# A change to a kernel

A Trainium2 kernel in raw Bass. Each change is traced through the code before it is run; then its result is given, and at the end why.

## The inputs

The reference program's inputs, by name, type and shape:

~~~text
x: float32 [2, 512, 512]
ctx_1024: float32 [2, 8192, 512]
mask_SxS2_bk0: bool [512, 8192]
L0_xattn_Wq: float32 [512, 512]
L0_xattn_bq: float32 [512]
L0_xattn_Wk: float32 [512, 512]
L0_xattn_bk: float32 [512]
L0_xattn_Wv: float32 [512, 512]
L0_xattn_bv: float32 [512]
L0_attn_W_dq: float32 [512, 128]
L0_attn_W_uq: float32 [128, 512]
L0_attn_W_dkv: float32 [512, 128]
L0_attn_W_uk: float32 [128, 512]
L0_attn_W_uv: float32 [128, 512]
L0_attn_W_o: float32 [512, 512]
L0_ffn_sim_matrix: float32 [512, 16]
L0_ffn_gates: float32 [16]
L0_ffn_q_proj: float32 [16, 512, 128]
L0_ffn_k_proj: float32 [16, 512, 128]
L0_ffn_v_proj: float32 [16, 512, 128]
L0_ffn_o_proj: float32 [16, 128, 512]
~~~

## The kernel

This version passes the check below. Parts that the changes do not touch are left out, as marked.

~~~python
from contextlib import ExitStack
import concourse.bass as bass
from concourse import mybir
F32 = mybir.dt.float32
F32R = mybir.dt.float32r
I32 = mybir.dt.int32
U8 = mybir.dt.uint8
ALU = mybir.AluOpType
ACT = mybir.ActivationFunctionType
AX = mybir.AxisListType
P = 128
B, S, D = 2, 512, 512
KEYS = 8192
NT = B * S // P
QT = S // P
DC = D // P
KB = 512
NB = KEYS // KB
# ... lines 19 to 21 left out
E, H = 16, 128
EPS = 1e-5
BIG = 1e30
LOWEST = -3e38
XSCALE = float(D) ** -0.5
class Mem:
    def __init__(self, nc, ctx, used=None):
        self.nc, self.ctx, self.used = nc, ctx, used
    def sb(self, name, shape, dt=F32):
        return self.ctx.enter_context(self.nc.sbuf_tensor(name, shape, dt))
    def sem(self, name):
        if self.used is None:
            return self.ctx.enter_context(self.nc.semaphore(name))
        self.used.append(self.nc.alloc_semaphore(name=name))
        return self.used[-1]
# ... lines 37 to 50 left out
def cross_attention(nc, T, io):
    with ExitStack() as ctx:
        m = Mem(nc, ctx, T["front_sems"])
        ps, x, ident, acc = T["ps"], T["x"], T["ident"], T["acc"]
# ... lines 55 to 71 left out
        bias = m.sb("mask_bias", [P, QT, KB])
# ... lines 73 to 75 left out
        rmax = m.sb("rmax", [P, NT])
        shift, corr, rsum = (m.sb(n, [P, NT, NB + 1]) for n in ("shift", "corr", "rsum"))
# ... lines 78 to 94 left out
        pool_step, dve_step = m.sem("a_pool_step"), m.sem("a_dve_step")
# ... lines 96 to 105 left out
        turned = [m.sem(f"ctx_turned{s}") for s in range(B)]
        split = [m.sem(f"ctx_split{s}") for s in range(B)]
# ... lines 108 to 111 left out
        p_ready, corr_ready = m.sem("p_ready"), m.sem("corr_ready")
        pt_ready, pthi_ready, ptlo_ready = m.sem("pt_ready"), m.sem("pt_hi_ready"), m.sem("pt_lo_ready")
        pv_ready, acc_done, l_step = m.sem("pv_ready"), m.sem("acc_done"), m.sem("l_step")
        SCORE, PT, PV, TURN = 0, 2, 4, 6
# ... lines 116 to 134 left out
        def tile(t):
            return slice(t * P, (t + 1) * P)
        with nc.Block() as block:
            @block.sync
            def _(sp):
                for s in range(B):
                    sp.sem_inc(ctx_in[s], 16)
                sp.sem_inc(mblk_in, 16)
                for i, n in enumerate(("bq", "bk")):
                    sp.dma_start(brow[i * DC:(i + 1) * DC], io[n].rearrange("(c p) -> c p", p=P)).then_inc(b_in, 16)
                xs = io["x"].rearrange("b (t p) d -> b p t d", p=P)
                for i, n in enumerate(("Wq", "Wk")):
                    sp.dma_start(wraw[:, i], io[n].rearrange("(c p) e -> p c e", p=P)).then_inc(w_in[i], 16)
                for b in range(B):
                    sp.dma_start(x[:, b * QT:(b + 1) * QT], xs[b]).then_inc(x_in[b], 16)
                for t in range(QT):
                    sp.dma_start(mask_rows[t], io["mask"].rearrange("(t p) k -> t p k", p=P)[t]).then_inc(mask_in[t], 16)
                sp.dma_start(T["latent"][:, 0:DC], io["Wv"].rearrange("(c p) e -> p c e", p=P)).then_inc(wv_in, 16)
                sp.dma_start(bv[:], io["bv"].rearrange("(a d) -> a d", a=1).to_broadcast([P, D])).then_inc(bv_in, 16)
                context = io["ctx"].rearrange("s (b k p) d -> s b p k d", k=KC, p=P)
                masks = io["mask"].rearrange("(t p) (b k) -> b p t k", p=P, k=KB)
                def load(r):
                    b = sp.value_load(live[0:1, bass.ds(r, 1)], min_val=0, max_val=NB - 1)
                    first = isinstance(r, int) and r == 0
                    for s in range(B):
                        if not first:
                            sp.wait_ge(turned[s], r * DC + DC)
                            apart(sp, T["waited"])
                            sp.wait_ge(split[s], r * 2 + 2)
                            apart(sp, T["waited"])
                        sp.dma_start(raw[:, s], context[s, b]).then_inc(ctx_in[s], 16)
                        if s == 0:
                            if not first:
                                sp.wait_ge(bias_ready, r * QT)
                                apart(sp, T["waited"])
                            sp.dma_start(mask[:], masks[b]).then_inc(mblk_in, 16)
                count = blocks(sp)
                load(0)
                load(1)
                sp.wait_ge(wv_split, 1 + DC)
                for i, n in enumerate(("dq", "dkv")):
                    sp.dma_start(T["dqkv"][:, i], io[n].rearrange("(c p) e -> p c e", p=P)).then_inc(T["weights_in"], 16)
                for n in ("uq", "uk", "uv"):
                    sp.dma_start(T[n][:], io[n]).then_inc(T["weights_in"], 16)
                taken(sp, count, load)
                for done in (*ctx_in, mblk_in):
                    sp.wait_ge(done, count * 16 + 32)
                    apart(sp, T["waited"])
            @block.gpsimd
            def _(pool):
# ... lines 185 to 225 left out
                def step(r):
                    first = isinstance(r, int)
# ... lines 228 to 252 left out
            def _(pe):
# ... lines 254 to 296 left out
                def query(i):
                    half, j = divmod(i, DC)
# ... lines 299 to 381 left out
                def step(r):
                    first = isinstance(r, int)
# ... lines 384 to 416 left out
            def _(act):
# ... lines 418 to 434 left out
                def query_hi(i):
                    half, j = divmod(i, DC)
                    act.wait_ge(g_ready, i + 1)
                    act.activation(ghi[:, j, half * 512:half * 512 + 512], ps[:, GB + i % 2], ACT.Identity,
                                   bias=wgcol[:, j:j + 1], scale=1.0).then_inc(g_hi, 1)
# ... lines 440 to 464 left out
                def probs(r, u):
                    act.wait_ge(shift_ready, r * NT + u + 1)
                    act.activation(p[:, u % 2], p[:, u % 2], ACT.Exp, bias=shift[:, u, bass.ds(r, 1)], scale=1.0,
                                   accum_out=rsum[:, u, bass.ds(r, 1)]).then_inc(p_ready, 1)
                    act.activation(corr[:, u, bass.ds(r, 1)], shift[:, u, bass.ds(r - 1, 1)], ACT.Exp,
                                   bias=shift[:, u, bass.ds(r, 1)], scale=-1.0).then_inc(corr_ready, 1)
# ... lines 471 to 474 left out
                def step(r):
                    first = isinstance(r, int)
# ... lines 477 to 494 left out
            def _(dve):
# ... lines 496 to 549 left out
                def query_lo(i):
                    half, j = divmod(i, DC)
# ... lines 552 to 622 left out
                def row_max(r, u):
# ... lines 624 to 628 left out
                    dve.tensor_tensor_reduce(out=p[:, u % 2], in0=ps[:, SCORE + u % 2], in1=bias[:, u % QT],
                                             scale=1.0, scalar=LOWEST, op0=ALU.add, op1=ALU.max,
                                             accum_out=rmax[:, u:u + 1]).then_inc(score_read, 1)
# ... lines 632 to 638 left out
                def accumulate(r, u):
# ... lines 640 to 643 left out
                    dve.scalar_tensor_tensor(out=acc[:, u % NT], in0=acc[:, u % NT], scalar=corr[:, u % NT, bass.ds(back, 1)],
                                             in1=ps[:, PV + u % 2], op0=ALU.mult, op1=ALU.add).then_inc(acc_done, 1)
                def constants():
                    dve.wait_ge(c_turned, 1)
                    step_(dve.tensor_reduce(c[:], ps[:, PV + 1, 0:2 * NT].rearrange("p (t a) -> p t a", a=2), AX.X, ALU.add))
                    dve.tensor_scalar(c[:], c[:], bb[:, 0:1], XSCALE, ALU.add, ALU.mult).then_inc(c_read, 1)
                def step(r):
                    first = isinstance(r, int)
                    for u in range(NT):
# ... lines 653 to 655 left out
                        if first and u == 1:
                            constants()
                        if u >= 1 or not first:
                            probs_lo(r, u - 1)
                        if u >= 2 or not first:
# ... lines 661 to 666 left out
                dve.wait_ge(state_set, 3)
                taken(dve, count, step)
                probs_lo(count + 1, -1)
                accumulate(count + 1, -2)
# ... lines 671 to 677 stand in the diff
    UNITS = [(b, g) for b in range(B) for g in range(3)]
    PARTS = (((0, 0, 0),), ((1, 512, 0),), ((3, 896, 0), (2, 1024, P)))
    SPAN = ((0, 512), (512, 384), (896, 384))
    COLUMN = {kt: at for part in PARTS for kt, at, _ in part}
    NU = len(UNITS)
    RING, XRING = 3, 3
    LOADS = 3 * 16
    NS = NH // 2 * B
    Q3 = 3 * H
# ... lines 687 to 692 left out
    GROUPS = [(which, c, half) for c in range(DC) for half in range(2) for which in range(2)]
# ... lines 694 to 699 left out
    with ExitStack() as ctx:
        m = Mem(nc, ctx)
        ps, x, ident, acc = T["ps"], T["x"], T["ident"], T["acc"]
        seen, lsum, linv, scale = (m.sb(n, [P, NT]) for n in ("seen", "lsum", "linv", "scale"))
# ... lines 704 to 716 left out
        with ExitStack() as in_heads:
            g = Mem(nc, in_heads)
            tri, closed_r, ident_r = g.sb("tri", [P, S]), g.sb("closed", [P, P], F32R), g.sb("ident_twice", [P, 2, P], F32R)
            rmax, sums_all, inv_all = g.sb("head_max", [P, 2, NT]), g.sb("head_sums", [P, P]), g.sb("head_sums_inv", [P, P])
# ... lines 721 to 723 left out
        qkT = m.sb("head_qkT", [P, 4, DC, B * S], F32R)
        oThi, oTlo = qkT[:, 0], qkT[:, 1]
        xnhi, xnlo = qkT[:, 2], qkT[:, 3]
        with ExitStack() as in_heads:
# ... lines 728 to 737 left out
            pT = [g.sb(f"head_probsT{i}", [P, B, 1280])[:] for i in range(RING - 1)]
            mrow = [[g.sb(f"max_row_{h}{j}", [NT, P], F32R) for h in ("hi", "lo")] for j in range(2)]
        T["ohi"], T["olo"] = m.sb("O_hi", [P, E, D], F32R), m.sb("O_lo", [P, E, D], F32R)
# ... lines 741 to 751 left out
        dve_step, pool_step = m.sem("c_dve_step"), m.sem("c_pool_step")
        a_turned, a_hi, a_lo, v_ready, x_ready = (m.sem(n) for n in ("a_turned", "a_hi", "a_lo", "wv_ready", "x1_ready"))
# ... lines 754 to 765 left out
        unit_ready, p_ready = m.sem("unit_ready"), m.sem("hp_ready")
        pv_ready, o_copied, l_copied, o_split = m.sem("hpv_ready"), m.sem("ho_copied"), m.sem("hl_copied"), m.sem("o_split")
# ... lines 768 to 775 left out
        turned, hi_ready, lo_ready = m.sem("xn3_turned"), m.sem("xn3_hi"), m.sem("xn3_lo")
# ... lines 777 to 780 left out
        raw_in = [m.sem(f"expert_in{j}") for j in range(2)]
        split = [m.sem(f"expert_split{j}") for j in range(2)]
        y_ready, y_added = m.sem("y_ready"), m.sem("y_added")
        A_TURN, AV, X_TURN, LAT = 0, 2, 4, 6
# ... lines 785 to 790 stand in the diff
            return slice(t * P, (t + 1) * P)
        def rows_(a):
            return a.unsqueeze(2).to_broadcast([P, NT, E])
        def cols_(a):
            return a.unsqueeze(1).to_broadcast([P, NT, E])
        with nc.Block() as block:
            @block.sync
            def _(sp):
                def load(h):
                    c, j = divmod(h, HC)
                    sp.wait_ge(qk_lo, (c + 1) * PER)
                    if h >= HC:
                        sp.wait_ge(unit_ready, (h - HC + 1) * NU)
                    at = slice(j * DK, (j + 1) * DK)
                    for i, src in enumerate((qkT[at, 0:4:2, c], qkT[at, 0:4:3, c], qkT[at, 1:3, c])):
                        sp.dma_start(qk3[j][i * DK:(i + 1) * DK].bitcast(F32), src.bitcast(F32)).then_inc(qk_in[j], 16)
                for j in range(2):
                    sp.sem_inc(split[j], 4)
                sp.dma_start(sim[:], io["sim"].rearrange("(c p) e -> p c e", p=P)).then_inc(g_in, 16)
                sp.dma_start(gates[:], io["gates"].rearrange("(a e) -> a e", a=1).to_broadcast([P, E])).then_inc(g_in, 16)
                sp.wait_ge(a_turned, NT)
                sp.dma_start(wraw, io["Wo"].rearrange("(c p) e -> p c e", p=P)).then_inc(wo_in, 16)
                def spread(c):
                    sp.wait_ge(inv_ready, c + 1)
                    if c >= 1:
                        sp.wait_ge(o_split, B * c)
                    at = slice(c * HC * NT, (c + 1) * HC * NT)
                    sp.dma_start(inv_rows[at], inv_all[at]).then_inc(inv_out, 16)
                    sp.wait_ge(inv_out, 16 * (c + 1))
                    for j in range(HC):
                        h = c * HC + j
                        row = inv_rows[h * NT:(h + 1) * NT].rearrange("(a t) r -> a (t r)", a=1)
                        sp.dma_start(oT[j * DK:(j + 1) * DK, SPREAD_IN[c]], row.to_broadcast([DK, B * S])).then_inc(spread_in, 16)
                for h in range(NH):
                    load(h)
                    if h in (10, 14):
                        spread((h - 10) // 4)
                spread(2)
                sp.wait_ge(pv_ready, NS)
                qkv = [io[n].rearrange("e (c p) h -> e p c h", p=P) for n in ("qp", "kp", "vp")]
                with sp.Fori(1, E // 2 + 1) as r:
                    for j in range(2):
                        e = r * 2 + (j - 2)
                        sp.wait_ge(split[j], r * 4)
                        apart(sp, T["waited"])
                        for n in range(3):
                            sp.dma_start(raw[j][:, :, n], qkv[n][e]).then_inc(raw_in[j], 16)
# ... lines 838 to 843 stand in the diff
                def max_rows(h):
                    j = h % HC
                    pool.wait_ge(max_lo, h + 1)
# ... lines 847 to 850 left out
                for n, n_ in enumerate(("uq", "uk", "uv")):
                    pool.tensor_copy(lhi_w[n], T[n_]).then_inc(w_split, 1)
                    pool.wait_ge(w_split, 2 * n + 1)
                    pool.tensor_tensor(llo_w[n], T[n_], lhi_w[n].bitcast(F32), ALU.subtract).then_inc(w_split, 1)
                pool.memset(eps[:], EPS).then_inc(eps_set, 1)
                link(pool.memset(tri[:], 0.0))
                pool.affine_select(out=tri[:, S - P:S], in_=tri[:, S - P:S], compare_op=ALU.is_ge, fill=-BIG, base=0,
                                   pattern=[[-1, P]], channel_multiplier=1).then_inc(tri_set, 1)
                pool.wait_ge(tri_set, 1)
                pool.tensor_copy(closed_r[:], tri[:, S - P:S]).then_inc(tri_set, 1)
                pool.tensor_copy(ident_r[:], ident[:].unsqueeze(1).to_broadcast([P, 2, P])).then_inc(tri_set, 1)
                pool.iota(rev_i[:], pattern=[[-1, E]], base=E, channel_multiplier=0).then_inc(rev_set, 1)
# ... lines 863 to 865 left out
                pool.tensor_tensor(simsq[:], sim[:], sim[:], ALU.mult).then_inc(simsq_ready, 1)
                pool.tensor_copy(simh[:, :, 0], sim[:]).then_inc(sim_split, 1)
                pool.wait_ge(sim_split, 1)
                pool.tensor_tensor(simh[:, :, 1], sim[:], simh[:, :, 0].bitcast(F32), ALU.subtract).then_inc(sim_split, 1)
# ... lines 870 to 874 left out
                def sums(s):
                    pair, b = divmod(s, B)
# ... lines 877 to 882 left out
                def normalise(c, b):
# ... lines 884 to 887 left out
                    pool.tensor_tensor(oTlo[:, c, side(b)], oT[:, c, side(b)], oThi[:, c, side(b)].bitcast(F32),
                                       ALU.subtract).then_inc(o_split, 1)
# ... lines 890 to 899 left out
                with pool.Fori(1, E // 2 + 1) as r:
                    for j in range(2):
# ... lines 902 to 905 left out
                        pool.wait_ge(y_added, r * U + (j * NT - NT))
                        apart(pool, T["waited"])
                        raw_j = raw[j][:].rearrange("p c n h -> p c (n h)")
                        pool.tensor_copy(whi[j], raw_j).then_inc(split[j], 1)
                        pool.wait_ge(split[j], r * 4 + 1)
                        pool.tensor_tensor(wlo[j], raw_j, whi[j].bitcast(F32), ALU.subtract).then_inc(split[j], 1)
                        pool.tensor_copy(T["ohi"][:, bass.ds(e, 1)], oraw[:].unsqueeze(1)).then_inc(split[j], 1)
# ... lines 913 to 918 stand in the diff
                def turn_acc(t):
                    if t >= 2:
                        pe.wait_ge(a_lo, t - 1)
                    for d in range(DC):
                        ins = pe.transpose(ps[:, A_TURN + t % 2, d * P:(d + 1) * P], acc[:, t, d * P:(d + 1) * P], ident[:])
                    ins.then_inc(a_turned, 1)
                def attended(t):
                    pe.wait_ge(a_lo, t + 1)
                    if t >= 2:
                        pe.wait_ge(x_ready, t - 1)
# ... lines 929 to 942 left out
                def latent(i):
                    half, which = divmod(i, 2)
                    pe.wait_ge(x_copied, (half + 1) * QT)
# ... lines 946 to 952 left out
                def group(n):
                    which, c, half = GROUPS[n]
# ... lines 955 to 984 left out
                def unit(h, u):
                    j, (b, g) = h % HC, UNITS[u]
                    if u == 0:
                        pe.wait_ge(max_in[j], (h // HC + 1) * 32)
                    n = h * NU + u
                    if n >= 3:
                        pe.wait_ge(p_ready, n - 2)
                    for kt, _, col in PARTS[g]:
                        wide, k0 = S - kt * P, b * S + kt * P
                        pe.matmul(ps[:, UNIT + g, col:col + wide], qk3[j][:, 1, k0:k0 + P], qk3[j][:, 0, k0:k0 + wide],
                                  start=col == 0, stop=False, skip_group_check=True)
                    n = len(PARTS[g])
                    pe.matmul(ps[:, UNIT + g, 0:n * P], closed_r[:], ident_r[:, 0:n].rearrange("p n q -> p (n q)"), start=False,
                              stop=True, skip_group_check=True).then_inc(unit_ready, 1)
# ... lines 999 to 1045 left out
                for k in range(NH + 2):
                    def rows(*ts):
# ... lines 1048 to 1104 left out
                def expert(r, n):
                    j, t = divmod(n, NT)
                    if t == 0:
                        pe.wait_ge(split[j], r * 4 + 2)
                    pe.wait_ge(y_added, r * U + (n + 1 - NT))
                    i = 0
                    for d in range(DC):
                        for a, b in ((xnhi, whi), (xnlo, whi), (xnhi, wlo)):
                            ins = pe.matmul(ps[:, YBANK[t], 0:Q3], a[:, d, tile(t)], b[j][:, d], start=i == 0,
                                            stop=i == 3 * DC - 1)
                            i += 1
                    ins.then_inc(y_ready, 1)
# ... lines 1117 to 1143 left out
                expert(1, 1)
# ... lines 1145 to 1147 left out
                expert(1, 2)
# ... lines 1149 to 1152 left out
                expert(1, 3)
# ... lines 1154 to 1160 left out
                pe.wait_ge(lo_ready, NT)
                expert(1, 4)
                expert(1, 5)
                expert(1, 6)
# ... lines 1165 to 1173 stand in the diff
                    act.wait_ge(a_turned, t + 1)
                    if t >= 2:
                        act.wait_ge(v_ready, t - 1)
                    act.copy(aThi[:, t % 2], ps[:, A_TURN + t % 2].rearrange("p (c r) -> p c r", c=DC)).then_inc(a_hi, 1)
                def columns(t):
                    act.wait_ge(x_turned, t + 1)
                    act.copy(xnT[:, :, t * P:(t + 1) * P], ps[:, X_TURN + t % 2].rearrange("p (c r) -> p c r", c=DC)).then_inc(x_copied, 1)
                def latent_hi(i):
                    half, which = divmod(i, 2)
                    act.wait_ge(l_ready, i + 1)
                    act.copy(lhi[:, which, side(half)], ps[:, LAT + i % 2]).then_inc(lhi_ready, 1)
                def group_hi(n):
                    which, c, half = GROUPS[n]
                    act.wait_ge(qk_ready, n + 1)
                    act.copy(qkT[:, 2 * which, c, side(half)], ps[:, GBANK[n]]).then_inc(qk_hi, 1)
                def val_copy(t):
                    act.wait_ge(val_ready, t + 1)
                    act.copy(v[:, t], ps[:, LAT + t % 2]).then_inc(val_copied, 1)
                def max_high(h):
# ... lines 1193 to 1195 left out
                    act.activation(mrow[h % 2][0][:], ps[0:NT, TURN, 0:P], ACT.Copy, scale=-1.0).then_inc(max_hi, 1)
                def probs(h, u):
                    b, g = UNITS[u]
                    at, n = SPAN[g]
                    act.wait_ge(unit_ready, h * NU + u + 1)
# ... lines 1201 to 1203 left out
                def outputs(s):
                    pair, b = divmod(s, B)
# ... lines 1206 to 1210 left out
                def late_high(s):
                    pair, b = divmod(s, B)
# ... lines 1213 to 1215 left out
                def sums(s):
                    pair = s // B
# ... lines 1218 to 1276 left out
                act.copy(colsq[:], ps[:, COLSQ, 0:E]).then_inc(colsq_copied, 1)
# ... lines 1278 to 1287 left out
                act.wait_ge(colsq_copied, 2)
                act.activation(norm_e, colsq[:], ACT.Sqrt).then_inc(norm_ready, 1)
                act.wait_ge(sq_ready, NT)
                act.activation(norm_n, rowsq, ACT.Sqrt).then_inc(norm_ready, 1)
# ... lines 1292 to 1297 stand in the diff
                link(dve.tensor_scalar(seen[:], T["m_run"][:], -0.5 * BIG, None, ALU.is_gt))
                link(dve.tensor_tensor(lsum[:], T["l_run"][:], seen[:], ALU.mult))
                link(dve.reciprocal(linv[:], lsum[:]))
                link(dve.tensor_tensor(scale[:], linv[:], seen[:], ALU.mult))
                def acc_lo(t):
                    dve.wait_ge(a_hi, t + 1)
                    dve.tensor_tensor(aTlo[:, t % 2], ps[:, A_TURN + t % 2].rearrange("p (c r) -> p c r", c=DC),
                                      aThi[:, t % 2].bitcast(F32), ALU.subtract).then_inc(a_lo, 1)
                def add(t):
                    dve.wait_ge(v_ready, t + 1)
                    dve.scalar_tensor_tensor(out=x[:, t], in0=ps[:, AV + t % 2], scalar=scale[:, t:t + 1], in1=x[:, t],
                                             op0=ALU.mult, op1=ALU.add).then_inc(x_ready, 1)
                    dve.wait_ge(x_ready, t + 1)
                    link(dve.bn_stats(stats[:, t, :], x[:, t, :]))
                    link(dve.bn_aggr(mv[:, t, :], stats[:, t, :]))
                    dve.tensor_scalar(varp[:, t:t + 1], mv[:, t, 1:2], EPS, None, ALU.add).then_inc(var_ready, 1)
                def normed(t):
                    dve.wait_ge(std_ready, t + 1)
                    link(dve.reciprocal(rstd[:, t:t + 1], std[:, t:t + 1]))
                    if t >= XRING:
                        dve.wait_ge(x_turned, t - XRING + 1)
                    dve.tensor_scalar(xn[:, t % XRING], x[:, t], mv[:, t, 0:1], rstd[:, t:t + 1], ALU.subtract,
                                      ALU.mult).then_inc(xn_ready, 1)
                def latent_lo(i):
                    half, which = divmod(i, 2)
# ... lines 1323 to 1325 left out
                def group_lo(n):
                    which, c, half = GROUPS[n]
# ... lines 1328 to 1330 left out
                def row_max(h, t):
# ... lines 1332 to 1335 left out
                    dve.tensor_tensor_reduce(out=ps[:, ROW + t % 2, 0:n], in0=ps[:, ROW + t % 2, 0:n], in1=tri[:, S - n:S],
                                             scale=1.0, scalar=LOWEST, op0=ALU.add, op1=ALU.max,
                                             accum_out=rmax[:, h % 2, t:t + 1]).then_inc(row_read, 1)
# ... lines 1339 to 1372 left out
                def late(s):
                    pair, b = divmod(s, B)
# ... lines 1375 to 1436 left out
                link(dve.tensor_tensor(sel1, sel1, rows_(idle), ALU.mult))
# ... lines 1438 to 1440 left out
                link(dve.tensor_scalar(on, on, BIG, -BIG, ALU.mult, ALU.add))
                link(dve.tensor_tensor(g_on, g_on, on, ALU.add))
                link(dve.tensor_reduce(gmax, g_on, AX.X, ALU.max))
                dve.tensor_tensor(key, g_on, rows_(gmax), ALU.subtract).then_inc(x_asked, 1)
                dve.wait_ge(x_exp, 1)
                link(dve.tensor_reduce(gsum, ex, AX.X, ALU.add))
                link(dve.reciprocal(ginv, gsum))
                link(dve.tensor_tensor(w[:], ex, rows_(ginv), ALU.mult))
                def add_expert(r, n):
                    j, t = divmod(n, NT)
                    dve.wait_ge(y_added, r * U + (n + 1 - NT))
                    dve.wait_ge(y_ready, r * U + (n + 1))
                    dve.scalar_tensor_tensor(out=y[:, t], in0=ps[:, YBANK[t], 0:Q3], scalar=w[:, t, bass.ds(r * 2 + (j - 2), 1)],
                                             in1=y[:, t], op0=ALU.mult, op1=ALU.add).then_inc(y_added, 1)
                for t in range(NT):
                    dve.wait_ge(y_ready, U + t + 1)
# ... lines 1457 to 1654 stand in the diff
        T = {"ps": ctx.enter_context(nc.psum_tensor("ps", [P, 8, 512], F32))}
        T["x"] = m.sb("x", [P, NT, D])
        T["ident"] = m.sb("ident", [P, P])
        T["ones"] = m.sb("ones", [P, P])
# ... lines 1659 to 1663 left out
        T["w"], T["y"] = m.sb("w", [P, NT, E]), T["acc"][:, :, 0:3 * H]
        with ExitStack() as late:
            m = Mem(nc, late)
            T["m_run"], T["l_run"] = m.sb("m_run", [P, NT]), m.sb("l_run", [P, NT])
            with ExitStack() as until_experts:
                T["latent"] = Mem(nc, until_experts).sb("latent_weights", [P, 5, D])
            with ExitStack() as until_experts:
                T["latent_lo"] = Mem(nc, until_experts).sb("latent_weights_lo", [P, 5, D], F32R)
            T["raw1"], T["oraw"] = m.sb("expert_raw1", [P, DC, 3, H]), m.sb("expert_out_raw", [P, D])
            T["gate_words"] = m.sb("gate_words", [P, D])
            T["dqkv"] = T["latent"][:, 0:2].rearrange("p i (c e) -> p i c e", e=DCQ)
            T["uq"], T["uk"], T["uv"] = (T["latent"][:, 2 + i] for i in range(3))
# ... lines 1676 to 1683 stand in the diff
        "sim": "L0_ffn_sim_matrix", "gates": "L0_ffn_gates", "qp": "L0_ffn_q_proj", "kp": "L0_ffn_k_proj",
        "vp": "L0_ffn_v_proj", "op": "L0_ffn_o_proj"}
def kernel(**inputs):
    import numpy as _np
# ... lines 1688 to 1691 left out
    arrays, io = {}, {}
    for name, key in _INS.items():
# ... lines 1694 to 1696 left out
        io[name] = nc.dram_tensor(f"in_{name}_dram", a.shape, dt, kind="ExternalInput").ap()
    out = nc.dram_tensor("out_dram", (B, S, D), _mybir.dt.from_np(_np.dtype("float32")), kind="ExternalOutput").ap()
    program(nc, io, out)
    r = _run(nc, [arrays], core_ids=[0])
    return r.results[0]["out_dram"]
~~~

## The check

Each version is built for the chip and then run in the instruction-level simulator with its race detector on. The run must end, and the outputs must be finite and agree with the reference within bounds. A version can fail by a data race, a semaphore race, a deadlock, NaN or inf, wrong values, a read of memory that it has not written, or a refusal by the build. The simulator fills memory that was never written with NaN and refuses most reads of bytes that still belong to an earlier tile.

## Change 1, to the kernel above

~~~diff
--- before.py
+++ after.py
@@ -671,7 +671,191 @@
                 accumulate(count + 1, -1)
                 dve.wait_ge(shift_ready, count * NT + NT)
                 dve.tensor_tensor(m_run[:].unsqueeze(2), c[:].unsqueeze(2), shift[:, :, bass.ds(count, 1)], ALU.subtract)
-def attention_and_experts(nc, T, io):
+def expert_attention(m, T, y_added, split, out):
+    SC = float(H) ** -0.5
+    ASIDE = 4
+    NA = E // ASIDE
+    ROUNDS = NT + 3
+    ps, x, ident, w, y = T["ps"], T["x"], T["ident"], T["w"], T["y"]
+    qkT, p, pT, rmax, nb, rsum, rinv, o, ohi, olo, aside, aside_sum = T["attention"]
+    dve_step = m.sem("g_dve_step")
+    qk_turned, qk_copied = m.sem("qk_turned"), m.sem("qk_copied")
+    s_ready, r_ready, nb_ready, p_ready = m.sem("ys_ready"), m.sem("yr_ready"), m.sem("ynb_ready"), m.sem("yp_ready")
+    pt_ready, pt_copied, pv_ready, o_ready = m.sem("ypt_ready"), m.sem("ypt_copied"), m.sem("ypv_ready"), m.sem("yo_ready")
+    o_turned, o_hi, o_lo = m.sem("yo_turned"), m.sem("yo_hi"), m.sem("yo_lo")
+    unit_ready, added, set_aside, aside_added = (m.sem(n) for n in ("o_unit_ready", "unit_added", "set_aside", "aside_added"))
+    x_ready, stored = m.sem("x3_ready"), m.sem("stored")
+    SCORE, TURN, PT, PV, UNIT = 0, 2, 3, 4, 5
+    QK = ((5, 4), (5, 6))
+    ALL = (E + 2) * NT
+    BESIDE = (("tile", 4), ("qk", 0), ("tile", 5), (0, 0), ("tile", 6), (1, 0), (1, 1), ("tile", 7), (2, 1), (2, 2), ("qk", 1),
+              (2, 0), (3, 2), (3, 3), (3, 0), (3, 1), (4, 2), (4, 0), (4, 1), (4, 3))
+    UNITS = [(2 * pair + i, e) for pair in range(NT // 2) for e in range(E) for i in range(2)]
+    by_act = [e % ASIDE == 1 for t, e in UNITS]
+    acts = [sum(by_act[:n + 1]) for n in range(len(UNITS))]
+    dves = [n + 1 - a for n, a in enumerate(acts)]
+    def schedule(tile, turned, round_, unit):
+        for what, n in BESIDE:
+            if what == "tile":
+                tile(n)
+            elif what == "qk":
+                turned(n)
+            else:
+                round_(what, n)
+        rest = [(i, part) for i in range(5, ROUNDS) for part in range(4)]
+        for n in range(len(UNITS)):
+            unit(n)
+            if n % 4 == 2 and rest:
+                round_(*rest.pop(0))
+    def sync(sp):
+        rows = out.rearrange("b (t p) d -> (b t) p d", p=P)
+        for t in range(NT):
+            sp.wait_ge(x_ready, t + 1)
+            sp.dma_start(rows[t], x[:, t]).then_inc(stored, 16)
+        sp.wait_ge(stored, 16 * NT)
+    def tensor(pe, tile):
+        def turn_qk(b):
+            for which in range(2):
+                pe.wait_ge(y_added, ALL - NT + (b + 1) * QT)
+                for k in range(QT):
+                    ins = pe.transpose(ps[:, QK[b][which], k * P:(k + 1) * P], y[:, b * QT + k, which * H:(which + 1) * H], ident[:])
+                ins.then_inc(qk_turned, 1)
+        def round_(i, part):
+            if part == 0 and i < NT:
+                b = i // QT
+                if i % QT == 0:
+                    pe.wait_ge(qk_copied, 2 * b + 2)
+                if i >= 2:
+                    pe.wait_ge(p_ready, i - 1)
+                if i == 1:
+                    pe.wait_ge(y_added, ALL - NT + 5)
+                pe.matmul(ps[:, SCORE + i % 2], qkT[:, 0, i * P:(i + 1) * P], qkT[:, 1, b * S:(b + 1) * S],
+                          start=True, stop=True).then_inc(s_ready, 1)
+            if part == 1 and 1 <= i <= NT:
+                u = i - 1
+                pe.wait_ge(p_ready, u + 1)
+                if u >= 1:
+                    pe.wait_ge(pt_copied, u)
+                for k in range(QT):
+                    ins = pe.transpose(ps[:, PT, k * P:(k + 1) * P], p[:, u % 2, k * P:(k + 1) * P], ident[:])
+                ins.then_inc(pt_ready, 1)
+            if part == 2 and 2 <= i <= NT + 1:
+                u = i - 2
+                pe.wait_ge(pt_copied, u + 1)
+                if u >= 1:
+                    pe.wait_ge(o_ready, u)
+                for k in range(QT):
+                    ins = pe.matmul(ps[:, PV, 0:H], pT[:, u % 2, k * P:(k + 1) * P],
+                                    y[:, (u // QT) * QT + k, 2 * H:3 * H], start=k == 0, stop=k == QT - 1)
+                ins.then_inc(pv_ready, 1)
+            if part == 3 and i >= 3:
+                u = i - 3
+                pe.wait_ge(o_ready, u + 1)
+                if u >= 1:
+                    pe.wait_ge(o_lo, u)
+                pe.transpose(ps[:, TURN, 0:P], o[:, u], ident[:]).then_inc(o_turned, 1)
+        def unit(n):
+            t, e = UNITS[n]
+            if n == 0:
+                for half in split:
+                    pe.wait_ge(half, 4 * (E // 2 + 1))
+            if e == 0:
+                pe.wait_ge(o_lo, t + 1)
+                pe.wait_ge(qk_copied, 2 * B)
+            if n >= 3:
+                if by_act[n - 3]:
+                    pe.wait_ge(set_aside, acts[n - 3])
+                else:
+                    pe.wait_ge(added, dves[n - 3])
+            for i, (a, b) in enumerate(((ohi, T["ohi"]), (olo, T["ohi"]), (ohi, T["olo"]))):
+                ins = pe.matmul(ps[:, UNIT + n % 3], a[:, t], b[:, e], start=i == 0, stop=i == 2)
+            ins.then_inc(unit_ready, 1)
+        schedule(tile, turn_qk, round_, unit)
+    def scalar(act):
+        def copy_qk(b):
+            for which in range(2):
+                act.wait_ge(qk_turned, 2 * b + which + 1)
+                act.copy(qkT[:, which, b * S:(b + 1) * S], ps[:, QK[b][which]]).then_inc(qk_copied, 1)
+        def round_(i, part):
+            if part == 0 and i < NT:
+                act.wait_ge(nb_ready, i + 1)
+                if i >= 2:
+                    act.wait_ge(pt_ready, i - 1)
+                act.activation(p[:, i % 2], ps[:, SCORE + i % 2], ACT.Exp, bias=nb[:, i:i + 1], scale=SC,
+                               accum_out=rsum[:, i:i + 1]).then_inc(p_ready, 1)
+            if part == 1 and 1 <= i <= NT:
+                u = i - 1
+                act.wait_ge(pt_ready, u + 1)
+                if u >= 2:
+                    act.wait_ge(pv_ready, u - 1)
+                act.copy(pT[:, u % 2], ps[:, PT]).then_inc(pt_copied, 1)
+            if part == 3 and i >= 3:
+                u = i - 3
+                act.wait_ge(o_turned, u + 1)
+                act.copy(ohi[:, u], ps[:, TURN, 0:P]).then_inc(o_hi, 1)
+        def unit(n):
+            t, e = UNITS[n]
+            if by_act[n]:
+                act.wait_ge(unit_ready, n + 1)
+                if t >= 2 and e == 1:
+                    act.wait_ge(aside_added, (t - 1) * (NA - 1))
+                act.activation(aside[:, t % 2, e // ASIDE], ps[:, UNIT + n % 3], ACT.Copy,
+                               scale=w[:, t, e:e + 1]).then_inc(set_aside, 1)
+        schedule(lambda t: None, copy_qk, round_, unit)
+    def gpsimd(pool):
+        def unit(n):
+            t, e = UNITS[n]
+            if by_act[n] and e >= ASIDE:
+                k, i = e // ASIDE, t % 2
+                pool.wait_ge(set_aside, acts[n])
+                if k == 1:
+                    if t >= 2:
+                        pool.wait_ge(x_ready, t - 1)
+                    pool.tensor_tensor(aside_sum[:, i], aside[:, i, 0], aside[:, i, 1], ALU.add).then_inc(aside_added, 1)
+                else:
+                    pool.wait_ge(aside_added, (t - i) * (NA - 1) + 2 * (k - 2) + i + 1)
+                    pool.tensor_tensor(aside_sum[:, i], aside_sum[:, i], aside[:, i, k], ALU.add).then_inc(aside_added, 1)
+        schedule(lambda t: None, lambda b: None, lambda i, part: None, unit)
+    def vector(dve, tile):
+        last_add = {}
+        def round_(i, part):
+            if part == 0 and i < NT:
+                dve.wait_ge(s_ready, i + 1)
+                dve.tensor_reduce(rmax[:, i:i + 1], ps[:, SCORE + i % 2], AX.X, ALU.max).then_inc(dve_step, 1)
+                dve.wait_ge(dve_step, i + 1)
+                dve.tensor_scalar(nb[:, i:i + 1], rmax[:, i:i + 1], -SC, None, ALU.mult).then_inc(nb_ready, 1)
+            if part == 2 and 2 <= i <= NT + 1:
+                u = i - 2
+                dve.wait_ge(p_ready, u + 1)
+                dve.reciprocal(rinv[:, u:u + 1], rsum[:, u:u + 1]).then_inc(r_ready, 1)
+                dve.wait_ge(r_ready, u + 1)
+                dve.wait_ge(pv_ready, u + 1)
+                dve.tensor_scalar(o[:, u], ps[:, PV, 0:H], rinv[:, u:u + 1], None, ALU.mult).then_inc(o_ready, 1)
+            if part == 3 and i >= 3:
+                u = i - 3
+                dve.wait_ge(o_hi, u + 1)
+                dve.tensor_tensor(olo[:, u], ps[:, TURN, 0:P], ohi[:, u].bitcast(F32), ALU.subtract).then_inc(o_lo, 1)
+        def other_experts(t):
+            dve.wait_ge(added, last_add[t])
+            dve.wait_ge(aside_added, (t - t % 2) * (NA - 1) + 2 * (NA - 2) + t % 2 + 1)
+            dve.tensor_tensor(x[:, t], x[:, t], aside_sum[:, t % 2], ALU.add).then_inc(x_ready, 1)
+        def unit(n):
+            t, e = UNITS[n]
+            if not by_act[n]:
+                dve.wait_ge(unit_ready, n + 1)
+                if e > 0:
+                    dve.wait_ge(added, last_add[t])
+                dve.scalar_tensor_tensor(out=x[:, t], in0=ps[:, UNIT + n % 3], scalar=w[:, t, e:e + 1], in1=x[:, t],
+                                         op0=ALU.mult, op1=ALU.add).then_inc(added, 1)
+                last_add[t] = dves[n]
+            if e == 3 and t % 2 and t >= 3:
+                other_experts(t - 3)
+                other_experts(t - 2)
+        schedule(tile, lambda b: None, round_, unit)
+        other_experts(NT - 2)
+        other_experts(NT - 1)
+    return sync, tensor, scalar, gpsimd, vector
+def attention_and_experts(nc, T, io, out):
     HC = P // DK
     SC = float(DK) ** -0.5
     AHEAD = 2
@@ -785,6 +969,8 @@
         ROW, UNIT, TURN, PV = 0, 2, 5, 6
         X3_TURN, LOGITS, COLSQ = 6, 2, 5
         halves = ((0, 0), (1, 0), (0, 1))
+        attend = expert_attention(m, T, y_added, split, out)
+        attend_sync, attend_tensor, attend_scalar, attend_gpsimd, attend_vector = attend
         def side(half):
             return slice(half * S, half * S + S)
         def tile(t):
@@ -838,6 +1024,7 @@
                         sp.wait_ge(split[1 - j], r * 4 + 4 * j)
                         apart(sp, T["waited"])
                         sp.dma_start(oraw[:], io["op"][e]).then_inc(raw_in[j], 16)
+                attend_sync(sp)
             @block.gpsimd
             def _(pool):
                 link = chained(pool, pool_step)
@@ -913,6 +1100,7 @@
                         pool.wait_ge(split[j], r * 4 + 3)
                         pool.tensor_tensor(T["olo"][:, bass.ds(e, 1)], oraw[:].unsqueeze(1),
                                            T["ohi"][:, bass.ds(e, 1)].bitcast(F32), ALU.subtract).then_inc(split[j], 1)
+                attend_gpsimd(pool)
             @block.tensor
             def _(pe):
                 pe.sem_inc(y_ready, U)
@@ -1165,9 +1353,12 @@
                 pe.wait_ge(logits_read, 1)
                 for n in range(7, U):
                     expert(1, n)
-                with pe.Fori(2, E // 2 + 1) as r:
+                with pe.Fori(2, E // 2) as r:
                     for n in range(U):
                         expert(r, n)
+                for n in range(NT + QT):
+                    expert(E // 2, n)
+                attend_tensor(pe, lambda t: expert(E // 2, NT + t))
             @block.scalar
             def _(act):
                 def acc_hi(t):
@@ -1292,6 +1483,7 @@
                 act.activation(primed[:, 1:2], varp[:, NT - 1:NT], ACT.Exp, scale=-1.0).then_inc(colsq_copied, 1)
                 act.wait_ge(x_asked, 1)
                 act.activation(ex, key, ACT.Exp).then_inc(x_exp, 1)
+                attend_scalar(act)
             @block.vector
             def _(dve):
                 link = chained(dve, dve_step)
@@ -1457,198 +1649,18 @@
                     dve.tensor_scalar(y[:, t], ps[:, YBANK[t], 0:Q3], w[:, t, 0:1], None, ALU.mult).then_inc(y_added, 1)
                 for n in range(NT, U):
                     add_expert(1, n)
-                with dve.Fori(2, E // 2 + 1) as r:
+                with dve.Fori(2, E // 2) as r:
                     for n in range(U):
                         add_expert(r, n)
+                for n in range(NT + QT):
+                    add_expert(E // 2, n)
+                attend_vector(dve, lambda t: add_expert(E // 2, NT + t))
 def attention_memory(m, T):
     NA = E // 4
     T["attention"] = (m.sb("qkT", [P, 2, B * S]), m.sb("y_probs", [P, 2, S]), m.sb("y_probsT", [P, 2, S]),
                       *(m.sb("y_" + n, [P, NT]) for n in ("max", "nb", "sum", "inv")), m.sb("y_out", [P, NT, H]),
                       m.sb("y_outT_hi", [P, NT, P], F32R), m.sb("y_outT_lo", [P, NT, P], F32R),
                       m.sb("aside", [P, 2, NA, D]), m.sb("aside_sum", [P, 2, D]))
-def expert_attention(nc, T, io, out):
-    SC = float(H) ** -0.5
-    ASIDE = 4
-    NA = E // ASIDE
-    ROUNDS = NT + 3
-    with ExitStack() as ctx:
-        m = Mem(nc, ctx)
-        ps, x, ident, w, y = T["ps"], T["x"], T["ident"], T["w"], T["y"]
-        qkT, p, pT, rmax, nb, rsum, rinv, o, ohi, olo, aside, aside_sum = T["attention"]
-        dve_step = m.sem("g_dve_step")
-        qk_turned, qk_copied = m.sem("qk_turned"), m.sem("qk_copied")
-        s_ready, r_ready, nb_ready, p_ready = m.sem("ys_ready"), m.sem("yr_ready"), m.sem("ynb_ready"), m.sem("yp_ready")
-        pt_ready, pt_copied, pv_ready, o_ready = m.sem("ypt_ready"), m.sem("ypt_copied"), m.sem("ypv_ready"), m.sem("yo_ready")
-        o_turned, o_hi, o_lo = m.sem("yo_turned"), m.sem("yo_hi"), m.sem("yo_lo")
-        unit_ready, added, set_aside, aside_added = (m.sem(n) for n in ("unit_ready", "unit_added", "set_aside", "aside_added"))
-        x_ready, stored = m.sem("x3_ready"), m.sem("stored")
-        SCORE, TURN, PT, PV, UNIT = 0, 2, 3, 4, 5
-        UNITS = [(2 * pair + i, e) for pair in range(NT // 2) for e in range(E) for i in range(2)]
-        by_act = [e % ASIDE == 1 for t, e in UNITS]
-        acts = [sum(by_act[:n + 1]) for n in range(len(UNITS))]
-        dves = [n + 1 - a for n, a in enumerate(acts)]
-        def schedule(round_, unit):
-            parts = [(i, part) for i in range(ROUNDS) for part in range(4)]
-            first, rest = parts[:5 * 4], parts[5 * 4:]
-            for i, part in first:
-                round_(i, part)
-            for n in range(len(UNITS)):
-                unit(n)
-                if n % 4 == 2 and rest:
-                    round_(*rest.pop(0))
-        with nc.Block() as block:
-            @block.sync
-            def _(sp):
-                rows = out.rearrange("b (t p) d -> (b t) p d", p=P)
-                for t in range(NT):
-                    sp.wait_ge(x_ready, t + 1)
-                    sp.dma_start(rows[t], x[:, t]).then_inc(stored, 16)
-                sp.wait_ge(stored, 16 * NT)
-            @block.tensor
-            def _(pe):
-                def turn_qk(b):
-                    for which in range(2):
-                        if b == 1:
-                            pe.wait_ge(qk_copied, which + 1)
-                        for k in range(QT):
-                            ins = pe.transpose(ps[:, UNIT + which, k * P:(k + 1) * P], y[:, b * QT + k, which * H:(which + 1) * H], ident[:])
-                        ins.then_inc(qk_turned, 1)
-                def round_(i, part):
-                    if part == 0 and i < NT:
-                        b = i // QT
-                        if i in (0, 2):
-                            turn_qk(i // 2)
-                        if i % QT == 0:
-                            pe.wait_ge(qk_copied, 2 * b + 2)
-                        if i >= 2:
-                            pe.wait_ge(p_ready, i - 1)
-                        pe.matmul(ps[:, SCORE + i % 2], qkT[:, 0, i * P:(i + 1) * P], qkT[:, 1, b * S:(b + 1) * S],
-                                  start=True, stop=True).then_inc(s_ready, 1)
-                    if part == 1 and 1 <= i <= NT:
-                        u = i - 1
-                        pe.wait_ge(p_ready, u + 1)
-                        if u >= 1:
-                            pe.wait_ge(pt_copied, u)
-                        for k in range(QT):
-                            ins = pe.transpose(ps[:, PT, k * P:(k + 1) * P], p[:, u % 2, k * P:(k + 1) * P], ident[:])
-                        ins.then_inc(pt_ready, 1)
-                    if part == 2 and 2 <= i <= NT + 1:
-                        u = i - 2
-                        pe.wait_ge(pt_copied, u + 1)
-                        if u >= 1:
-                            pe.wait_ge(o_ready, u)
-                        for k in range(QT):
-                            ins = pe.matmul(ps[:, PV, 0:H], pT[:, u % 2, k * P:(k + 1) * P],
-                                            y[:, (u // QT) * QT + k, 2 * H:3 * H], start=k == 0, stop=k == QT - 1)
-                        ins.then_inc(pv_ready, 1)
-                    if part == 3 and i >= 3:
-                        u = i - 3
-                        pe.wait_ge(o_ready, u + 1)
-                        if u >= 1:
-                            pe.wait_ge(o_lo, u)
-                        pe.transpose(ps[:, TURN, 0:P], o[:, u], ident[:]).then_inc(o_turned, 1)
-                def unit(n):
-                    t, e = UNITS[n]
-                    if e == 0:
-                        pe.wait_ge(o_lo, t + 1)
-                        pe.wait_ge(qk_copied, 2 * B)
-                    if n >= 3:
-                        if by_act[n - 3]:
-                            pe.wait_ge(set_aside, acts[n - 3])
-                        else:
-                            pe.wait_ge(added, dves[n - 3])
-                    for i, (a, b) in enumerate(((ohi, T["ohi"]), (olo, T["ohi"]), (ohi, T["olo"]))):
-                        ins = pe.matmul(ps[:, UNIT + n % 3], a[:, t], b[:, e], start=i == 0, stop=i == 2)
-                    ins.then_inc(unit_ready, 1)
-                schedule(round_, unit)
-            @block.scalar
-            def _(act):
-                def copy_qk(b):
-                    for which in range(2):
-                        act.wait_ge(qk_turned, 2 * b + which + 1)
-                        act.copy(qkT[:, which, b * S:(b + 1) * S], ps[:, UNIT + which]).then_inc(qk_copied, 1)
-                def round_(i, part):
-                    if part == 0 and i < NT:
-                        if i in (0, 2):
-                            copy_qk(i // 2)
-                        act.wait_ge(nb_ready, i + 1)
-                        if i >= 2:
-                            act.wait_ge(pt_ready, i - 1)
-                        act.activation(p[:, i % 2], ps[:, SCORE + i % 2], ACT.Exp, bias=nb[:, i:i + 1], scale=SC,
-                                       accum_out=rsum[:, i:i + 1]).then_inc(p_ready, 1)
-                    if part == 1 and 1 <= i <= NT:
-                        u = i - 1
-                        act.wait_ge(pt_ready, u + 1)
-                        if u >= 2:
-                            act.wait_ge(pv_ready, u - 1)
-                        act.copy(pT[:, u % 2], ps[:, PT]).then_inc(pt_copied, 1)
-                    if part == 3 and i >= 3:
-                        u = i - 3
-                        act.wait_ge(o_turned, u + 1)
-                        act.copy(ohi[:, u], ps[:, TURN, 0:P]).then_inc(o_hi, 1)
-                def unit(n):
-                    t, e = UNITS[n]
-                    if by_act[n]:
-                        act.wait_ge(unit_ready, n + 1)
-                        if t >= 2 and e == 1:
-                            act.wait_ge(aside_added, (t - 1) * (NA - 1))
-                        act.activation(aside[:, t % 2, e // ASIDE], ps[:, UNIT + n % 3], ACT.Copy,
-                                       scale=w[:, t, e:e + 1]).then_inc(set_aside, 1)
-                schedule(round_, unit)
-            @block.gpsimd
-            def _(pool):
-                def unit(n):
-                    t, e = UNITS[n]
-                    if by_act[n] and e >= ASIDE:
-                        k, i = e // ASIDE, t % 2
-                        pool.wait_ge(set_aside, acts[n])
-                        if k == 1:
-                            if t >= 2:
-                                pool.wait_ge(x_ready, t - 1)
-                            pool.tensor_tensor(aside_sum[:, i], aside[:, i, 0], aside[:, i, 1], ALU.add).then_inc(aside_added, 1)
-                        else:
-                            pool.wait_ge(aside_added, (t - i) * (NA - 1) + 2 * (k - 2) + i + 1)
-                            pool.tensor_tensor(aside_sum[:, i], aside_sum[:, i], aside[:, i, k], ALU.add).then_inc(aside_added, 1)
-                schedule(lambda i, part: None, unit)
-            @block.vector
-            def _(dve):
-                last_add = {}
-                def round_(i, part):
-                    if part == 0 and i < NT:
-                        dve.wait_ge(s_ready, i + 1)
-                        dve.tensor_reduce(rmax[:, i:i + 1], ps[:, SCORE + i % 2], AX.X, ALU.max).then_inc(dve_step, 1)
-                        dve.wait_ge(dve_step, i + 1)
-                        dve.tensor_scalar(nb[:, i:i + 1], rmax[:, i:i + 1], -SC, None, ALU.mult).then_inc(nb_ready, 1)
-                    if part == 2 and 2 <= i <= NT + 1:
-                        u = i - 2
-                        dve.wait_ge(p_ready, u + 1)
-                        dve.reciprocal(rinv[:, u:u + 1], rsum[:, u:u + 1]).then_inc(r_ready, 1)
-                        dve.wait_ge(r_ready, u + 1)
-                        dve.wait_ge(pv_ready, u + 1)
-                        dve.tensor_scalar(o[:, u], ps[:, PV, 0:H], rinv[:, u:u + 1], None, ALU.mult).then_inc(o_ready, 1)
-                    if part == 3 and i >= 3:
-                        u = i - 3
-                        dve.wait_ge(o_hi, u + 1)
-                        dve.tensor_tensor(olo[:, u], ps[:, TURN, 0:P], ohi[:, u].bitcast(F32), ALU.subtract).then_inc(o_lo, 1)
-                def other_experts(t):
-                    dve.wait_ge(added, last_add[t])
-                    dve.wait_ge(aside_added, (t - t % 2) * (NA - 1) + 2 * (NA - 2) + t % 2 + 1)
-                    dve.tensor_tensor(x[:, t], x[:, t], aside_sum[:, t % 2], ALU.add).then_inc(x_ready, 1)
-                def unit(n):
-                    t, e = UNITS[n]
-                    if not by_act[n]:
-                        dve.wait_ge(unit_ready, n + 1)
-                        if e > 0:
-                            dve.wait_ge(added, last_add[t])
-                        dve.scalar_tensor_tensor(out=x[:, t], in0=ps[:, UNIT + n % 3], scalar=w[:, t, e:e + 1], in1=x[:, t],
-                                                 op0=ALU.mult, op1=ALU.add).then_inc(added, 1)
-                        last_add[t] = dves[n]
-                    if e == 3 and t % 2 and t >= 3:
-                        other_experts(t - 3)
-                        other_experts(t - 2)
-                schedule(round_, unit)
-                other_experts(NT - 2)
-                other_experts(NT - 1)
 def program(nc, io, out):
     with ExitStack() as ctx:
         m = Mem(nc, ctx)
@@ -1676,8 +1688,7 @@
             T["front_sems"] = []
             cross_attention(nc, T, io)
             reusable_last(nc, T["front_sems"])
-            attention_and_experts(nc, T, io)
-            expert_attention(nc, T, io, out)
+            attention_and_experts(nc, T, io, out)
 _INS = {"x": "x", "ctx": "ctx_1024", "mask": "mask_SxS2_bk0", "Wq": "L0_xattn_Wq", "bq": "L0_xattn_bq",
         "Wk": "L0_xattn_Wk", "bk": "L0_xattn_bk", "Wv": "L0_xattn_Wv", "bv": "L0_xattn_bv", "dq": "L0_attn_W_dq",
         "uq": "L0_attn_W_uq", "dkv": "L0_attn_W_dkv", "uk": "L0_attn_W_uk", "uv": "L0_attn_W_uv", "Wo": "L0_attn_W_o",
~~~

### Trace

1. Hunks in order.
 - `expert_attention` loses its own `ExitStack` and `Block`. It now takes `m, T, y_added, split, out`, allocates 21 semaphores and returns five engine functions. The head name `unit_ready` becomes `o_unit_ready`. The QK turns move from banks 5, 6 to `QK = ((5, 4), (5, 6))`, and the list `BESIDE` mixes y tiles 4..7 with rounds 0..4.
 - The `attend_*` calls are appended to sync, gpsimd, tensor, scalar and vector.
 - The PE and DVE loops `Fori(2, E // 2 + 1)` become `Fori(2, E // 2)`, then a static n = 0..11, then tiles through `schedule`.
 - The old function, its call and the block boundary between the phases go. `attention_memory` is unchanged.

2. Trip counts. NT = 8, E = 16, and U is two experts of NT tiles, 16. `Fori(1, E // 2 + 1)` serves eight pairs, so the end is exclusive. `Fori(2, 8)` gives r = 2..7. The static part is r = 8, n = 0..11, and `expert(E // 2, NT + t)` for t = 4..7 gives n = 12..15. PE and DVE use the same split. BESIDE names tiles 4, 5, 6, 7 once each. With integers, the weight column `r * 2 + (j - 2)` is 14 or 15, in range.

3. Does `ALL` match y_added? The wait `r * U + (n + 1 - NT)` is 17 for (1, 8), which needs the add of (1, 0). So the count starts at 16 and add (r, n) brings it to r*16 + n + 1. The last, (8, 15), gives 144, and `ALL = (E + 2) * NT` is 144. `turn_qk(0)` waits 136 + 4 = 140, which is add (8, 11): y tiles 0..3 final. `turn_qk(1)` waits 144. Both y inputs are closed by these waits.

4. Which rounds are present? Active parts: i = 0 has part 0; i = 1 has 0 and 1; i = 2 has 0, 1, 2; i = 3 and 4 have all four. BESIDE lists 1 + 2 + 3 + 4 + 4 = 14 of them, none twice. `rest` holds i = 5..10, 24 parts, and 128 units offer 32 places at `n % 4 == 2`. All are placed.

5. Can the new order deadlock?
 - PE: tile 4, qk 0 (waits 140), tile 5, (0,0) waits qk_copied 2, tile 6, (1,0) waits y_added 141, (1,1) waits p_ready 1, tile 7.
 - DVE: tiles 4 and 5, then (0,0) on s_ready 1, tile 6, (1,0), tile 7. Its (0,0) needs only PE's tiles 4, 5 and the score. It gives nb_ready 1; ACT gives p_ready 1, and PE goes on to tile 7.
 - (2,1) needs p_ready 2 and pt_copied 1. (2,2) needs pt_copied 1. qk 1 needs 144, which DVE reached before its own (2,2). No cycle.
 - (2,0) needs p_ready 1; ACT there needs pt_ready 1. (3,2) needs pt_copied 2 and o_ready 1. (3,3) needs o_ready 1. (3,0) needs p_ready 2. (3,1) needs p_ready 3, supplied by (2,0). ACT (3,1) needs pv_ready 1.
 - (4,2) needs pt_copied 3 and o_ready 2; (4,0) needs qk_copied 4; (4,1) needs p_ready 4; (4,3) needs o_ready 2 and o_lo 1. Each was produced earlier in the order.

6. Does the reordering break p, pT or `o`? ACT (2,0) overwrites p[0] after pt_ready 1. DVE reads only rsum, a column per tile. ACT (3,1) overwrites pT[0] after pv_ready 1. PV is rewritten for u = 1 after o_ready 1. `copy_qk(1)` writes columns 512..1023 of qkT while rounds 2 and 3 read 0..511. Disjoint or guarded in every case.

7. PSUM banks. `YBANK` is left out. The constraints: banks 5 and 4 are rewritten after tiles 0..3 are added. Bank 0 is written after the same wait. Bank 1 has its own wait, `ALL - NT + 5`, for tile 4. Bank 3 is written at (1,1), after p_ready 1, which follows DVE's add of tile 5. Bank 4 at (2,2) was QK data, copied before (0,0) passed. Bank 2 at (3,3) follows o_ready 1, which DVE gives after tile 7's add. Bank 6 at qk 1 and banks 5..7 of the units follow 144.
 Printed lines about the order: tile 7 of the first pass waits `logits_read` with `LOGITS = 2`, and tiles 4..6 wait until the turns in banks from `X3_TURN = 6` are finished. Those suit tile 7 in bank 2 and two of tiles 4..6 in banks 6 and 7. The extra wait suits tile 4 in bank 1. No printed line contradicts the mapping. The Trainium skill's PSUM page makes a collision a matter of bank and quadrant, so these waits are the right kind; the actual list stays unseen.

8. What did the removed block boundary order?
 - O_hi/O_lo: `pe.wait_ge(half, 4 * (E // 2 + 1))` waits 36. `split[j]` starts at 4 and Pool adds 4 per trip for 8 trips, so 36 is the final value. Every copy and subtraction is covered before unit 0.
 - `w` read by ACT: unit_ready follows PE, which waited for y_added 144; DVE produced w through `link` before those adds.
 - x: DVE's unit add follows unit_ready, later than all routing work, which fed w. The stores wait for `x_ready`, t + 1.
 - The units' banks after ACT's copies: `qk_copied, 2 * B` at e == 0.
 - Pool's aside adds wait for `set_aside`, and DVE for `aside_added`; those counts are unchanged.

9. Do T["attention"] buffers alias bytes still used by tiles 4..7? ACT now writes qkT, p and pT while PE may still read xnhi, xnlo, whi and wlo, and while Pool may still be splitting O weights. The call of `attention_memory` is in left-out lines. It is not between the two phase calls, so the buffers already had addresses fixed elsewhere. Overlap with live data cannot be shown from printed lines; this stays open. `aside` is only written after all y work.

10. Resources and operands. The 21 semaphores are now held together with the phase's own. The name clash `unit_ready` was avoided by the rename. PE writes only PSUM, Pool touches only SBUF, and the bank shapes are unchanged: 4 × 128 columns fit one bank.

11. Weighing. Counts, order and hand-overs replacing the boundary all hold. The riskiest new access is the early QK turn into banks 5 and 4 during the last expert, closed by `pe.wait_ge(y_added, ALL - NT + (b + 1) * QT)`. The unprinted placement of the attention buffers and `YBANK` carries the remaining risk, a data race. The forecast is that the version passes.

Verdict before the run: it passes the check (chance of passing: 77 in 100).

### Result

The version passed the check. It also gave the right result on a Trainium2 chip.

## Why change 1 passed

A near version failed with a data race:

~~~text
RaceCondition: Single-core race (core 0)
READ(O_hi) without proper synchronization with prior op WRITE(O_hi) which is Pool instruction #222, but this READ is only synchronized with Pool instructions through #221.
Prior Instruction I-2963 :  PL TensorCopy out=[dt.float32r@O_hi_set:R[Pool_tmp_2970][[8192, 128], [1, 512]]] in=[dt.float32@expert_out_raw_set:[[512, 128], [1, 512]]]  update:S[expert_split1]++1
[cut]
~~~

From that version to this one:

~~~diff
--- before.py
+++ after.py
@@ -672,5 +672,5 @@
                 dve.wait_ge(shift_ready, count * NT + NT)
                 dve.tensor_tensor(m_run[:].unsqueeze(2), c[:].unsqueeze(2), shift[:, :, bass.ds(count, 1)], ALU.subtract)
-def expert_attention(m, T, y_added, out):
+def expert_attention(m, T, y_added, split, out):
     SC = float(H) ** -0.5
     ASIDE = 4
@@ -757,4 +757,7 @@
         def unit(n):
             t, e = UNITS[n]
+            if n == 0:
+                for half in split:
+                    pe.wait_ge(half, 4 * (E // 2 + 1))
             if e == 0:
                 pe.wait_ge(o_lo, t + 1)
@@ -967,5 +970,5 @@
         X3_TURN, LOGITS, COLSQ = 6, 2, 5
         halves = ((0, 0), (1, 0), (0, 1))
-        attend = expert_attention(m, T, y_added, out)
+        attend = expert_attention(m, T, y_added, split, out)
         attend_sync, attend_tensor, attend_scalar, attend_gpsimd, attend_vector = attend
         def side(half):
~~~

The easiest thing to lose with the separate `nc.Block()` is the ordering between Pool's last split of the O weights and the tensor engine's first unit. In `expert`, the tensor engine waits only for `split[j]` at `r * 4 + 2`, which is 34 when r = 8. That covers the copies into `whi` and `wlo`. The writes of `T["ohi"]` and `T["olo"]` bring the count to 35 and 36.

The new `unit` closes this at n == 0 for both halves: `pe.wait_ge(half, 4 * (E // 2 + 1))` waits for 36. `split[j]` starts at 4 and gains 4 in each of 8 trips, so 36 is its final value.

The near version lacked that wait. Its message names a READ of O_hi against the Pool TensorCopy I-2963, which updates `expert_split1` and is Pool #222, with ordering only through #221. That fits the `wlo` subtraction being covered and the next copy not. The reader is likely the unit matmul on `T["ohi"]`, since the message is cut before naming it. The rule is the message's, and the Trainium skill's architecture page agrees: engines run in parallel and are ordered only by semaphores. Before the change, the boundary between the blocks protected these reads. The near version on a chip: not run.

The trace in hindsight. The forecast was right. Step 8 decided it: the wait for 36 on both `split` semaphores covers every O-weight write, the place where the near version raced. Steps 1 and 10 give a false count: "21 semaphores". `expert_attention` allocates 20, namely 1 + 2 + 4 + 4 + 3 + 4 + 2. Step 1 is also false in "The head name `unit_ready` becomes `o_unit_ready`": the heads keep `m.sem("unit_ready")`, and it is the semaphore in `expert_attention` that is renamed. The other counts hold: 140, 141 and 144 for `y_added`, 14 rounds in `BESIDE`, and 24 parts in 32 places.

Step 7 inferred `YBANK` and step 9 left the placement of `T["attention"]` open; both rest on left-out lines, as does step 10 on `reusable_last`. The simulator pass found no race there and the build accepted the semaphores. The chip gave the right result, which does not by itself prove every ordering.

To carry over. When two blocks are merged into one, list every buffer the first phase's producers write for the second, and check that the consumer waits for a count that covers each producer's last write of what it reads, not for an earlier count that covers only other buffers on the same semaphore.
